# Relational graph message passing with LSTM gates, feed-forward block and node ranking

A Trainium2 kernel in raw Bass, and a series of changes to it. Each change is traced through the code, then its result is given.

The kernel normalises node features, runs a two-layer message network for two relations on PE, and stores scaled fp16 high and low halves of the messages through `stage` to the DRAM `table`. Gathered message rows then land in `ring`, DVE builds one-hot tiles in `onehot`, and PE accumulates each 128-node block in one of two `AG` banks. ACT copies the high half to `agg_hi` and DVE's `close()` adds the low half into one of eight `agg` slots. The Python list `steps_of` gives PE, ACT and DVE one order of block visits, dense work on the first blocks, gates, MLP, hidden layers and ranking. Semaphores such as `big_full`, `big_free`, `agg_full`, `agg_copied` and `agg_done` order buffers between engines.

## The inputs

The reference program's inputs, by name, type and shape:

~~~text
x: float32 [3125, 256]
src: int32 [100000]
dst: int32 [100000]
edge_type_2: int32 [100000]
L0_gnn_W_rel: float32 [2, 256, 256]
L0_gnn_b_rel: float32 [2, 256]
L0_gnn_W_ih: float32 [1024, 256]
L0_gnn_b_ih: float32 [1024]
L0_gnn_b_hh: float32 [1024]
L0_gnn_W1: float32 [128, 256]
L0_gnn_b1: float32 [128]
L0_gnn_W2: float32 [128, 128]
L0_gnn_b2: float32 [128]
L0_gnn_W3: float32 [256, 128]
L0_gnn_b3: float32 [256]
L0_ffn_attention_mask: float32 [8, 1, 1, 256]
L0_ffn_wr: float32 [256, 1]
L0_ffn_br: float32 [1]
L0_ffn_w1: float32 [256, 1024]
L0_ffn_b1: float32 [1024]
L0_ffn_w2: float32 [1024, 256]
L0_ffn_b2: float32 [256]
~~~

## The kernel

This version passes the check below. Parts that the changes do not touch are left out, as marked.

~~~python
from contextlib import ExitStack
import concourse.bass as bass
from concourse import mybir
ALU = mybir.AluOpType
ACT = mybir.ActivationFunctionType
AX = mybir.AxisListType
F32 = mybir.dt.float32
F16 = mybir.dt.float16
I32 = mybir.dt.int32
ds = bass.ds
P = 128
EPS = 1e-5
PAD_DST = 30000
def build(nc, x, src, dst, rel, w_rel_t, b_rel_col, b_rel_row, w_ih_t, b_ih_col, b_hh_col, w1_t, b1_col, w2_t, b2_col,
          w3_t, b3_row, wr_row, br_one, f1, f1_col, f2, f2_row, out):
    N, D = x.shape
    E = src.shape[0]
    H = f1.shape[1]
    KC = D // P
    HC = H // P
    NB = -(-N // P)
    NS = -(-NB // 4)
    LAST = N - (NB - 1) * P
    TE = -(-E // P)
    TC = -(-(TE + 4) // P)
    TW = TC * P
    RQ = 6
    QP = -(-(-(-TE // 4) + 1) // RQ) * RQ
    NSEL = max(1, int(0.5 * N)) - 1
    W = 2 * D
    HOT = 2
    A = 2 * NB
    PARTS = 2
    SLACK = 32.0
    GAP = 11.0
    GN = 512 // A
    GC = GN * A
    HG = -(-HOT * P // GN)
    CN = HG * GN
    MK = 4
    ML = -(-A // MK)
    CENTER = NB * P // 2
    OR = 4
    SCALE = 64.0
    MAX_TILES = 2048 // P
    AB = 8
    assert D == 256 and CENTER <= 2048 and NB * P < PAD_DST and 3 * TW <= NB * P and (QP + RQ) * 4 <= TW
    def blocks(s):
        return min(4, NB - 4 * s)
    with ExitStack() as ctx:
        def sb(name, shape, dt=F32):
            return ctx.enter_context(nc.sbuf_tensor(name, shape, dt))
        def sem(name):
            return ctx.enter_context(nc.semaphore(name))
        table = nc.dram_tensor("message_table", [2 * NB * P, W], F16).ap()
        X = sb("X", [P, NB, D])
        late = sb("late", [P, NB * D + 6 * 512 + HC * 512])
        Y = late[:, 0:NB * D].rearrange("p (t d) -> p t d", d=D)
        G = late[:, NB * D:NB * D + 6 * 512].rearrange("p (g n) -> p g n", g=6)
        big = late[:, NB * D + 6 * 512:NB * D + (6 + HC) * 512]
        counts = late[:, NB * D:].bitcast(F16)[:, 0:A * CN].rearrange("p (a n) -> p a n", a=A)
        ring = sb("ring", [P, RQ * 4 * W], F16)
        prep = ring[:, :].bitcast(F32)
        raw_i = ring[:, :].bitcast(I32)
        def pv(n, v=prep):
            return v[:, n * TW:(n + 1) * TW]
        prep_g = late[:, NB * D:NB * D + 6 * 512]
        src_i, dst_i, rel_i = pv(0, raw_i), pv(1, raw_i), pv(2, raw_i)
        dst_f, row_f = pv(3), pv(4)
        tmin_b, tmax_b = pv(5), pv(0, prep_g)
        up, down = pv(1, prep_g), pv(2, prep_g)
        tmp, keys_i, keys_i2 = dst_f, src_i, rel_i
        dst16 = sb("dst16", [P, TW], F16)
        iota_b = sb("iota_b", [P, 2, P], F16)
        rowT = sb("rowT", [P, TW], I32)
        rows4 = sb("rows4", [P, RQ * 4], I32)
        onehot = sb("onehot", [P, OR * 4 * P], F16)
        hT = big[:, :].rearrange("p (c n) -> p c n", c=HC)
        h1T = big[:, 0:2048].rearrange("p (r c n) -> p r c n", r=2, c=KC)
        stage = big[:, 2048:4096].bitcast(F16).rearrange("p (b t w) -> p b t w", b=2, t=4)
        w_all = sb("w_all", [P, NB * P])
        dstT = w_all[:, 2 * TW:3 * TW]
        mring = sb("mring", [P, 2, MK, W], F16)
        oh_row = sb("oh_row", [P, 4, P], F16)
        oh_key = sb("oh_key", [P, 4, GC], F16)
        iota16 = sb("iota16", [P, 512], F16)
        kb = w_all[:, 0:2 * TW].rearrange("p (t k) -> p t k", k=2)
        kb4 = sb("kb4", [P, 4, 2])
        fT = sb("fT", [P, KC, 512])
        aggT = sb("aggT", [P, KC, 512])
        hnT = G[:, 0:2, :]
        n2 = sb("n2", [P, 4, D])
        agg = sb("agg", [P, AB, D])
        agg_hi = sb("agg_hi", [P, D])
        diag = sb("diag", [P, 4, P])
        mflat = mring[:, :, :, :].rearrange("p b a w -> p (b a w)")
        diag_lists = mflat.bitcast(F32)[:, 0:2 * TC * P].rearrange("p (c n) -> p c n", n=P)
        junk = mflat.bitcast(mybir.dt.bfloat16)[:, 0:NB * P]
        WR = sb("WR", [P, 2, KC, D])
        WI = sb("WI", [P, KC, 3 * D])
        W1 = sb("W1", [P, KC, P])
        W2 = sb("W2", [P, P])
        W3 = sb("W3", [P, D])
        F1 = sb("F1", [P, KC, H])
        F2 = sb("F2", [P, HC, D])
        br_col = sb("br_col", [P, 4])
        br_row = sb("br_row", [1, 2 * D])
        bi = sb("bi", [P, 6])
        bh = sb("bh", [P, 6])
        bg = sb("bg", [P, 6])
        b1 = sb("b1", [P, 1])
        b2 = sb("b2", [P, 1])
        b3 = sb("b3", [P, D])
        wr = sb("wr", [P, D])
        br = sb("br", [P, 1])
        fb1 = sb("fb1", [P, HC])
        fb2 = sb("fb2", [P, D])
        ident = sb("ident", [P, P])
        ones = sb("ones", [P, P])
        zeros = sb("zeros", [P, 512], F16)
        iota = sb("iota", [P, P])
        pcol = sb("pcol", [P, 1])
        before = sb("before", [P, P])
        lo_g = sb("lo_g", [P, 2])
        nodes = sb("nodes", [P, HOT])
        tiles_of = sb("tiles_of", [P, HOT])
        st = sb("st", [P, 4, 6])
        mv = sb("mv", [P, NB, 2])
        ve = sb("ve", [P, NB])
        sd = sb("sd", [P, NB])
        rs = sb("rs", [P, NB])
        wcol = sb("wcol", [P, NB])
        tmm = sb("tmm", [P, 2, TC])
        rng = sb("rng", [P, 3])
        q_i = sb("q_i", [1, 2 * P], I32)
        q_f = sb("q_f", [1, 2 * P])
        q0, q1 = q_f[:, 64:128], q_f[:, P + 64:2 * P]
        h0, h1 = q_f[:, 0:64], q_f[:, P:P + 64]
        okv = sb("okv", [1, 40])
        pn = sb("pn", [1, 6, 64])
        pf = sb("pf", [1, 6, 64])
        plan = sb("plan", [1, 8, 64], I32)
        rank4 = sb("rank4", [P, NB, 3 + NS])
        rank = sb("rank", [P, NB])
        mw = sb("mw", [P, NB])
        AG = [ctx.enter_context(nc.psum_tensor(f"AG{i}", [P, 512], F32)) for i in range(2)]
        BIG = [ctx.enter_context(nc.psum_tensor(f"BIG{i}", [P, 512], F32)) for i in range(4)]
        SM = [ctx.enter_context(nc.psum_tensor(f"SM{i}", [P, 512], F32)) for i in range(2)]
        x_in = sem("x_in")
        edges_in = sem("edges_in")
        pads_set = sem("pads_set")
        weights_in = sem("weights_in")
        bias_ready = sem("bias_ready")
        scaled = sem("scaled")
        consts = sem("consts")
# ... lines 156 to 177 left out
        idx_seen = sem("idx_seen")
        gathered = [sem(f"gathered{i}") for i in range(RQ)]
        landed = sem("landed")
        released = sem("released")
# ... lines 182 to 192 left out
        out_done = sem("out_done")
        big_items, sm_items, at = [], [], {}
        def note(kind, key):
            lst = big_items if kind == "big" else sm_items
            at[(kind,) + key] = len(lst)
            lst.append(key)
        steps_of = []
        def tallies(s):
            old, step = 4 * s, 4 if s < NS - 1 else 4 * NS
            first = [((s, t, min(t + step, old)), 0.8 * step) for t in range(0, old, step)]
            return first + [((s, t, t + 1), 1.0 + 0.14 * t) for t in range(old, old + blocks(s))]
        def schedule():
            quad = 4.4
            def quads_before(node):
                return TE / 4 * (min(node, N) / N) ** 0.5
            fill = [([("counts", g)], 3 + 2.2 * (1 + quads_before(GN * g + GN) - quads_before(GN * g))) for g in range(HG)]
            fill += [([("dense", k)], 2.0) for k in range(ML)]
            left = []
            for s in range(NS + 1):
                w = blocks(s) / 4 if s < NS else 0
                v = blocks(s - 1) / 4 if s else 0
                for n, (ph, k, c) in enumerate((("gates", s, 14 * w), ("down0", s - 1, 7 * v), ("mlp", s, 11 * w),
                                                ("down1", s - 1, 7 * v), ("hidden0", s, 9 * w), ("rank", s, 2 * w),
                                                ("hidden1", s, 8 * w))):
                    if ph == "hidden1" and k < NS:
                        left = tallies(k)
                        share = sum(x[1] for x in left) / 6
                    now = []
                    spent = 0.0
                    while left and ph != "rank" and spent + left[0][1] / 2 < share:
                        spent += left[0][1]
                        now.append(("tally", left.pop(0)[0]))
                    if ph == "hidden0":
                        now += [("tally", x[0]) for x in left]
                        left = []
                    if 0 <= k < NS:
                        now.append((ph, k))
                    if now:
                        fill.append((now, c))
            now = 0.0
            landed_at, seen_at = [], []
            for b in range(NB):
                ends = [round(quads_before(max(b + k / PARTS, HOT) * P) - quads_before(HOT * P)) for k in range(PARTS + 1)]
                for part in range(PARTS):
                    while len(landed_at) <= ends[part]:
                        q = len(landed_at)
                        landed_at.append(max([landed_at[-1] if q else 0.0] + seen_at[q - RQ:q - RQ + 1] * (q >= RQ)) + quad)
                    spent = 0.0
                    while fill and b >= HOT:
                        bundle, c = fill[0]
                        must = part == 0 and b >= AB and any(("gates", (b - AB) // 4) in x[0] for x in fill)
                        ready = all(kind in ("counts", "dense", "tally") or 4 * s + blocks(s) <= b for kind, s in bundle)
                        if not must and (not ready or now + c > landed_at[ends[part]] + SLACK
                                         or b >= AB and spent + c / 2 > GAP):
                            break
                        steps_of.extend(fill.pop(0)[0])
                        now += c
                        spent += c
                    steps_of.append(("visit" if part == 0 else "more", b))
                    now += 1.0
                    while len(seen_at) < ends[part + 1]:
                        q = len(seen_at)
                        if len(landed_at) <= q:
                            landed_at.append(max([landed_at[-1]] + seen_at[q - RQ:q - RQ + 1] * (q >= RQ)) + quad)
                        now = max(now, landed_at[q]) + 0.9
                        seen_at.append(now)
            for x in fill:
                steps_of.extend(x[0])
        def order():
            def turn(s):
                for c in range(KC):
                    note("big", ("featT", s, c))
            turn(0)
            for s in range(NS):
                for r in range(2):
                    for m in range(KC):
                        note("big", ("L1", s, r, m))
                if s + 1 < NS:
                    turn(s + 1)
                for r in range(2):
# ... lines 273 to 307 left out
        def chunks(kind):
            return range(0, HC // 2) if kind == "hidden0" else range(HC // 2, HC)
        def pieces(kind, s):
            h = -(-blocks(s) // 2)
            return range(0, h) if kind == "down0" else range(h, blocks(s))
# ... lines 313 to 361 left out
        def _(pool):
# ... lines 363 to 368 left out
            nc.gpsimd.iota(pcol[:, :], pattern=[[1, 1]], base=0, channel_multiplier=1,
                           allow_small_or_imprecise_dtypes=True).then_inc(consts, 1)
            nc.gpsimd.memset(ones[:, :], 1.0).then_inc(consts, 1)
            nc.gpsimd.memset(zeros[:, :], 0.0).then_inc(consts, 1)
            nc.gpsimd.iota(up, pattern=[[1, TW]], base=0, channel_multiplier=0,
# ... lines 374 to 399 left out
            for k in range(2):
                pool.wait_ge(stored[k], 16 * NS)
            pos = pool.alloc_register("pos")
            col = pool.alloc_register("col")
# ... lines 404 to 422 left out
        def _(act):
# ... lines 424 to 436 left out
            def big(*key):
                n = at[("big",) + key]
                act.wait_ge(big_full, n + 1)
                return BIG[n % 4]
            def roots(n, lo, hi):
                act.wait_ge(var_ready, n)
                nc.scalar.activation(sd[:, lo:hi], ve[:, lo:hi], ACT.Sqrt).then_inc(std_ready, 1)
            def turn(s):
                for c in range(KC):
                    b = big("featT", s, c)
                    n = blocks(s) * P
                    nc.scalar.activation(fT[:, c, 0:n], b[:, 0:n], ACT.Copy).then_inc(big_free, 1)
# ... lines 449 to 453 left out
            for s in range(NS):
                n = blocks(s) * P
                for r in range(2):
                    for m in range(KC):
                        b = big("L1", s, r, m)
                        nc.scalar.activation(h1T[:, r, m, 0:n], b[:, 0:n], ACT.Relu,
                                             bias=br_col[:, 2 * r + m:2 * r + m + 1],
                                             scale=SCALE).then_inc(big_free, 1)
                if s + 1 < NS:
                    turn(s + 1)
# ... lines 464 to 483 left out
            def load_table(k):
                if k < ML:
                    if k >= 2:
                        act.wait_ge(m_used, k - 1)
                    n = min(MK, A - k * MK)
                    act.dma_start(mring[:, k % 2, 0:n, :],
                                  table[k * MK * P:(k * MK + n) * P, :].rearrange("(a p) w -> p a w", p=P)).then_inc(m_in[k % 2], 16)
            for k in range(2):
                act.wait_ge(stored[k], 16 * NS)
            load_table(0)
            load_table(1)
            act.wait_ge(bias_ready, 1)
            for kind, s in steps_of:
                n = 0 if kind in ("visit", "more", "counts", "dense", "tally") else blocks(s) * P
                if kind == "more":
                    act.wait_ge(agg_full, s + 1)
                    if s:
                        act.wait_ge(agg_done, s)
                    nc.scalar.activation(agg_hi[:, :], AG[s % 2][:, 0:D], ACT.Copy, scale=1 / SCALE).then_inc(agg_copied, 1)
                elif kind == "counts":
                    b = big("counts", s)
                    nc.scalar.activation(counts[:, :, s * GN:(s + 1) * GN].rearrange("p a n -> p n a"),
                                         b[:, 0:GC].rearrange("p (n a) -> p n a", a=A), ACT.Copy).then_inc(big_free, 1)
                elif kind == "dense":
                    load_table(s + 2)
                    if s == ML - 1:
                        for c in range(KC):
                            b = big("hotT", c)
                            nc.scalar.activation(fT[:, c, 0:HOT * P], b[:, 0:HOT * P], ACT.Copy, scale=1 / SCALE).then_inc(big_free, 1)
                elif kind == "gates":
                    for c in range(KC):
# ... lines 515 to 537 left out
                elif kind == "rank":
                    b = big("wrow", s)
                    nc.scalar.activation(w_all[:, 4 * s * P:4 * s * P + n], b[:, 0:n], ACT.Copy).then_inc(big_free, 1)
        @block.tensor
        def _(pe):
            def big(*key):
                n = at[("big",) + key]
                if n >= 4:
                    pe.wait_ge(big_free, n - 3)
                return BIG[n % 4]
            def sm(*key):
                n = at[("sm",) + key]
                if n >= 2:
                    pe.wait_ge(sm_free, n - 1)
                return SM[n % 2]
            def read(*key):
                pe.wait_ge(big_free, at[("big",) + key] + 1)
            def turn(name, s, tile):
                for c in range(KC):
                    b = big(name, s, c)
                    for j in range(blocks(s)):
                        last = nc.tensor.transpose(b[:, j * P:(j + 1) * P], tile(j)[:, c * P:(c + 1) * P], ident[:, :])
                    last.then_inc(big_full, 1)
            def feat(s):
                if s == 0:
                    pe.wait_ge(consts, N_CONSTS)
                pe.wait_ge(feat_ready, s + 1)
                turn("featT", s, lambda j: Y[:, 4 * s + j, :])
# ... lines 566 to 568 left out
            for s in range(NS):
                n = blocks(s) * P
                read("featT", s, KC - 1)
                for r in range(2):
                    for m in range(KC):
                        b = big("L1", s, r, m)
                        for k in range(KC):
                            last = nc.tensor.matmul(b[:, 0:n], WR[:, r, k, m * P:(m + 1) * P], fT[:, k, 0:n],
                                                    start=(k == 0), stop=(k == KC - 1))
                        last.then_inc(big_full, 1)
                if s + 1 < NS:
                    feat(s + 1)
                for r in range(2):
                    read("L1", s, r, KC - 1)
                    for j in range(blocks(s)):
                        b = sm("L2", s, r, j)
                        for k in range(KC):
                            nc.tensor.matmul(b[:, 0:D], h1T[:, r, k, j * P:(j + 1) * P], WR[:, r, k, :],
                                             start=(k == 0), stop=False)
                        nc.tensor.matmul(b[:, 0:D], ones[0:1, :], br_row[:, r * D:(r + 1) * D],
                                         start=False, stop=True).then_inc(sm_full, 1)
                if s == 1:
                    pe.wait_ge(lists_ready, 1)
                    for i in range(4):
                        b = big("lists", i)
                        for c in range(4 * (i % 2), min(4 * (i % 2) + 4, TC)):
                            last = nc.tensor.transpose(b[:, (c % 4) * P:(c % 4 + 1) * P],
                                                       (dst_f if i < 2 else row_f)[:, c * P:(c + 1) * P], ident[:, :])
                        last.then_inc(big_full, 1)
                    pe.wait_ge(diag_ready, 1)
                    for i in range(4):
                        b = big("spread", i)
                        for c in range(4 * (i % 2), min(4 * (i % 2) + 4, TC)):
                            last = nc.tensor.matmul(b[:, (c % 4) * P:(c % 4 + 1) * P], ones[:, :],
                                                    diag_lists[:, (i // 2) * TC + c, :], start=True, stop=True)
                        last.then_inc(big_full, 1)
                    pe.wait_ge(range_ready, 1)
                    b = sm("ranges")
                    nc.tensor.transpose(b[0:1, 0:P], rng[:, 0:1], ident[:, :])
                    nc.tensor.transpose(b[0:1, P:2 * P], rng[:, 1:2], ident[:, :])
                    nc.tensor.transpose(b[0:1, 2 * P:3 * P], rng[:, 2:3], ident[:, :]).then_inc(sm_full, 1)
            def phase(kind, s):
                nb = blocks(s)
# ... lines 612 to 625 left out
                elif kind == "mlp":
# ... lines 627 to 632 left out
                    b = big("W2", s)
                    nc.tensor.matmul(b[:, 0:n], W2[:, :], aggT[:, 0, 0:n], start=True, stop=True).then_inc(big_full, 1)
                    read("W2", s)
                    for j in range(nb):
# ... lines 637 to 675 left out
            def visit(b, release):
                p = pe.snap(pos, min_val=1, max_val=NB * QP)
                v = pe.snap(seen, min_val=1, max_val=NB * QP + NB)
                oplace = pe.snap((v % OR) * (4 * P), min_val=0, max_val=(OR - 1) * 4 * P)
                place = pe.snap(((p - 1) % RQ) * (4 * W), min_val=0, max_val=(RQ - 1) * 4 * W)
                pe.wait_ge(landed, p)
                pe.wait_ge(oh_ready, v)
                for j in range(4):
                    mm = nc.tensor.matmul(AG[b % 2][:, :], onehot[:, ds(oplace + j * P, P)], ring[:, ds(place + j * W, W)],
                                          start=False, stop=False, skip_group_check=True)
                    if release and j == 0:
                        mm.then_inc(released, 1)
                mm.then_inc(oh_used, 1)
                pe.reg_add(seen, seen, 1)
            def segment(b, rest):
                row = 6 if rest else 2
                more = pe.value_load(plan[0:1, row, b:b + 1], min_val=0, max_val=QP)
# ... lines 693 to 702 left out
                if rest:
                    nc.tensor.matmul(AG[b % 2][:, 0:2], zeros[:, 0:P], zeros[:, 0:2], start=False, stop=True,
                                     skip_group_check=True).then_inc(agg_full, 1)
            def count(g):
                visits = pe.value_load(plan[0:1, 5, g:g + 1], min_val=1, max_val=QP)
                b = big("counts", g)
                nc.tensor.matmul(b[:, 510:512], zeros[:, 0:P], zeros[:, 0:2], start=True, stop=False,
                                 skip_group_check=True)
                with pe.Fori(0, visits):
                    v = pe.snap(hot_seen, min_val=1, max_val=HG * QP + 1)
                    for h in range(2):
                        pe.wait_ge(hot_ready[h], v + h)
                        for j in (2 * h, 2 * h + 1):
                            mm = nc.tensor.matmul(b[:, 0:GC], oh_row[:, j, :], oh_key[:, j, :],
                                                  start=False, stop=False, skip_group_check=True)
                        mm.then_inc(hot_used[h], 1)
                    pe.reg_add(hot_seen, hot_seen, 1)
                nc.tensor.matmul(b[:, 510:512], zeros[:, 0:P], zeros[:, 0:2], start=False, stop=True,
                                 skip_group_check=True).then_inc(big_full, 1)
# ... lines 722 to 750 left out
        def _(dve):
            steps = [0]
            def step(ins):
                steps[0] += 1
                ins.then_inc(v_step, 1)
                dve.wait_ge(v_step, steps[0])
            def sm(*key):
                n = at[("sm",) + key]
                dve.wait_ge(sm_full, n + 1)
                return SM[n % 2]
            dve.wait_ge(consts, N_CONSTS - 1)
            nc.vector.tensor_scalar(ident[:, :], iota[:, :], pcol[:, :], None, ALU.is_equal).then_inc(consts, 1)
            nc.vector.tensor_scalar(before[:, :], iota[:, :], pcol[:, :], None, ALU.is_lt)
            dve.wait_ge(x_in, 16 * (len(range(0, NB - 1, 8)) + 1))
            for n, (a, z) in enumerate(((0, 4), (4, NB))):
                for t in range(a, z):
                    step(nc.vector.bn_stats(st[:, t % 4, :], X[:, t, :]))
                    last = nc.vector.bn_aggr(mv[:, t, :], st[:, t % 4, :])
                step(last)
                nc.vector.tensor_scalar(ve[:, a:z], mv[:, a:z, 1], EPS, None, ALU.add).then_inc(var_ready, 1)
                dve.wait_ge(std_ready, n + 1)
                step(nc.vector.reciprocal(rs[:, a:z], sd[:, a:z]))
                for s in range(0 if a == 0 else 1, 1 if a == 0 else NS):
                    for t in range(4 * s, 4 * s + blocks(s)):
                        last = nc.vector.tensor_scalar(Y[:, t, :], X[:, t, :], mv[:, t, 0:1], rs[:, t:t + 1],
                                                       ALU.subtract, ALU.mult)
                    last.then_inc(feat_ready, 1)
                if n == 0:
                    dve.wait_ge(weights_in, 16 * N_LOADS)
                    nc.vector.tensor_scalar(br_row[:, :], br_row[:, :], SCALE, None, ALU.mult)
                    nc.vector.tensor_scalar(br_col[:, :], br_col[:, :], SCALE, None, ALU.mult).then_inc(scaled, 1)
            dve.wait_ge(edges_in, 16 * N_EDGE_LOADS)
            nc.vector.tensor_copy(dst_f, dst_i)
            step(nc.vector.scalar_tensor_tensor(row_f, rel_i, float(NB * P), src_i, ALU.mult, ALU.add))
            step(nc.vector.tensor_reduce(tmm[:, 0, :], dst_f.rearrange("p (c e) -> p c e", c=TC), AX.X, ALU.min))
            nc.vector.tensor_reduce(tmm[:, 1, :], dst_f.rearrange("p (c e) -> p c e", c=TC), AX.X,
                                    ALU.max).then_inc(lists_ready, 1)
            dve.wait_ge(lists_ready, 1)
            dve.wait_ge(consts, N_CONSTS)
            for m in range(2):
                for c in range(TC):
                    last = nc.vector.tensor_scalar(diag_lists[:, m * TC + c, :], ident[:, :], tmm[:, m, c:c + 1], None, ALU.mult)
            last.then_inc(diag_ready, 1)
            def lows(s):
                for r in range(2):
                    k = 2 * s + r
                    for j in range(blocks(s)):
                        i = at[("sm", "L2", s, r, j)]
                        dve.wait_ge(hi_ready, sum(1 for x in sm_items[:i + 1] if x[0] == "L2"))
                        nc.vector.scalar_tensor_tensor(stage[:, k % 2, j, D:W], SM[i % 2][:, 0:D], 0.0,
                                                       stage[:, k % 2, j, 0:D], ALU.max,
                                                       ALU.subtract).then_inc(sm_free, 1)
            def make_plan():
                dve.wait_ge(big_free, at[("big", "spread", 3)] + 1)
                for k in range(HOT):
                    step(nc.vector.tensor_scalar(tmp, tmin_b, nodes[:, k:k + 1], None, ALU.is_le))
                    step(nc.vector.scalar_tensor_tensor(tmp, tmax_b, nodes[:, k:k + 1], tmp, ALU.is_ge, ALU.mult,
                                                        accum_out=tiles_of[:, k:k + 1]))
                nc.vector.tensor_reduce(rng[:, 2:3], tiles_of[:, :], AX.X, ALU.max)
# ... lines 810 to 858 left out
            def norm2(s):
# ... lines 860 to 867 left out
                step(last)
                nc.vector.tensor_scalar(ve[:, t0:t0 + nb], mv[:, t0:t0 + nb, 1], EPS, None, ALU.add).then_inc(var_ready, 1)
                dve.wait_ge(std_ready, 3 + s)
                step(nc.vector.reciprocal(rs[:, t0:t0 + nb], sd[:, t0:t0 + nb]))
# ... lines 872 to 877 left out
                for j in range(nb):
                    t = t0 + j
                    nc.vector.tensor_tensor(X[:, t, :], X[:, t, :], n2[:, j, :], ALU.add)
                    nc.vector.tensor_tensor_reduce(out=junk[:, j * D:(j + 1) * D], in0=n2[:, j, :], in1=wr[:, :], scale=1.0,
                                                   scalar=0.0, op0=ALU.mult, op1=ALU.add,
                                                   accum_out=wcol[:, t:t + 1]).then_inc(v_step, 1)
                steps[0] += nb
                dve.wait_ge(v_step, steps[0])
                step(nc.vector.tensor_scalar(wcol[:, t0:t0 + nb], wcol[:, t0:t0 + nb], br[:, :], None, ALU.add))
            def phase(kind, s):
                n = blocks(s) * P
                if kind == "gates":
                    if s == 0:
                        dve.wait_ge(big_free, at[("big", "aggT", s, KC - 1)] + 1)
                        nc.vector.tensor_tensor(aggT[:, :, 0:HOT * P], aggT[:, :, 0:HOT * P], fT[:, :, 0:HOT * P],
                                                ALU.add).then_inc(hot_added, 1)
                    dve.wait_ge(big_free, at[("big", "gate", s, 3)] + 1)
                    nc.vector.tensor_tensor(G[:, 0:2, 0:n], G[:, 0:2, 0:n], G[:, 2:4, 0:n], ALU.mult).then_inc(c_ready, 1)
                    dve.wait_ge(tc_ready, s + 1)
                    dve.wait_ge(big_free, at[("big", "gate", s, 5)] + 1)
                    nc.vector.tensor_tensor(hnT[:, :, 0:n], G[:, 4:6, 0:n], G[:, 2:4, 0:n], ALU.mult).then_inc(hn_ready, 1)
                elif kind == "mlp":
                    norm2(s)
# ... lines 901 to 907 left out
            dve.reg_mov(seen, 1)
            col = dve.alloc_register("dve_col")
            def ranks(s):
                nb = blocks(s)
                for j in range(nb):
                    last = nc.vector.tensor_scalar(diag[:, j, :], ident[:, :], wcol[:, 4 * s + j:4 * s + j + 1], None, ALU.mult)
                last.then_inc(diag_ready, 1)
            def tally(s, lo_t, hi_t):
                dve.wait_ge(big_free, at[("big", "wrow", s)] + 1)
                start, end = 4 * s * P, min(4 * s * P + blocks(s) * P, N)
                def count(t, k, lo, hi, op):
                    if hi > lo:
                        step(nc.vector.tensor_scalar(junk[:, lo:hi], w_all[:, lo:hi], wcol[:, t:t + 1], None, op,
                                                     ALU.add, accum_out=rank4[:, t, k:k + 1]))
                for t in range(lo_t, hi_t):
                    if t < 4 * s:
                        count(t, 3 + s, start, end, ALU.is_gt)
                    else:
                        a, z = t * P, min(t * P + P, N)
                        count(t, 0, 0, a, ALU.is_ge)
                        count(t, 1, a, end, ALU.is_gt)
                        step(nc.vector.scalar_tensor_tensor(junk[:, a:z], w_all[:, a:z], wcol[:, t:t + 1], before[:, 0:z - a],
                                                            ALU.is_equal, ALU.mult, accum_out=rank4[:, t, 2:3]))
            hot_seen = dve.alloc_register("dve_hot_seen")
            dve.sem_inc(hot_ready[1], 1)
            dve.reg_mov(hot_seen, 1)
            def count_visits(g):
                q = dve.value_load(plan[0:1, 4, g:g + 1], min_val=0, max_val=QP - 1)
                visits = dve.value_load(plan[0:1, 5, g:g + 1], min_val=1, max_val=QP)
                dve.reg_mul(col, q, 4)
                with dve.Fori(0, visits):
                    v = dve.snap(hot_seen, min_val=1, max_val=HG * QP + 1)
                    c = dve.snap(col, min_val=0, max_val=4 * QP)
                    dve.wait_ge(hot_ready[1], v)
                    nc.vector.tensor_copy(kb4[:, :, :], kb[:, ds(c, 4), :]).then_inc(kb_ready, 1)
                    dve.wait_ge(kb_ready, v)
                    for h in range(2):
                        dve.wait_ge(hot_used[h], v)
                        for j in (2 * h, 2 * h + 1):
                            nc.vector.tensor_scalar(oh_row[:, j, :], iota16[:, 0:P], kb4[:, j, 0:1], None, ALU.is_equal)
                            last = nc.vector.tensor_scalar(oh_key[:, j, :], iota16[:, 0:GC], kb4[:, j, 1:2],
                                                           float(-g * GC), ALU.subtract, ALU.is_equal)
                        last.then_inc(hot_ready[h], 1)
                    dve.reg_add(hot_seen, hot_seen, 1)
                    dve.reg_add(col, col, 4)
            def visit(b):
                v = dve.snap(seen, min_val=1, max_val=NB * QP + NB)
                c = dve.snap(col, min_val=0, max_val=4 * QP)
                place = dve.snap((v % OR) * (4 * P), min_val=0, max_val=(OR - 1) * 4 * P)
                dve.wait_ge(oh_used, v)
                nc.vector.tensor_tensor(onehot[:, ds(place, 4 * P)].rearrange("p (t n) -> p t n", n=P),
                                        dst16[:, ds(c, 4)].unsqueeze(2).broadcast_to([P, 4, P]),
                                        iota_b[:, b % 2, :].unsqueeze(1).broadcast_to([P, 4, P]),
                                        ALU.is_equal).then_inc(oh_ready, 1)
                dve.reg_add(seen, seen, 1)
            def nodes_of(b):
                if b < NB:
                    nc.vector.tensor_scalar(iota_b[:, b % 2, :], iota16[:, 0:P], float(b * P - CENTER), None,
                                            ALU.add).then_inc(nodes_ready, 1)
            def segment(b, rest):
                row = 6 if rest else 2
                if not rest:
                    q = dve.value_load(plan[0:1, 0, b:b + 1], min_val=0, max_val=QP - 1)
                    dve.reg_mul(col, q, 4)
                    dve.wait_ge(nodes_ready, b + 1)
                    visit(b)
                    close()
                    nodes_of(b + 1)
                    open_block.append(b)
                q2 = dve.value_load(plan[0:1, 7 if rest else 1, b:b + 1], min_val=0, max_val=QP)
                more = dve.value_load(plan[0:1, row, b:b + 1], min_val=0, max_val=QP)
                dve.reg_mul(col, q2, 4)
                with dve.If(more > 0):
                    with dve.Fori(0, more):
                        visit(b)
                        dve.reg_add(col, col, 4)
            open_block = []
            def close():
                while open_block:
                    b = open_block.pop()
                    dve.wait_ge(agg_copied, b + 1)
                    if b % 4 == 0 and b >= AB:
                        dve.wait_ge(big_full, at[("big", "aggT", (b - AB) // 4, KC - 1)] + 1)
                    nc.vector.scalar_tensor_tensor(agg[:, b % AB, :], AG[b % 2][:, D:W], 1 / SCALE, agg_hi[:, :], ALU.mult,
                                                   ALU.add).then_inc(agg_done, 1)
            nodes_of(0)
            step(nc.vector.memset(rank4[:, :, :], 0.0))
            for kind, s in steps_of:
                if kind == "gates" and open_block and open_block[0] < 4 * s + blocks(s):
                    close()
                if kind in ("visit", "more"):
                    segment(s, kind == "more")
# ... lines 1000 to 1003 left out
                elif kind != "dense":
                    phase(kind, s)
            step(nc.vector.tensor_reduce(rank[:, :], rank4[:, :, :], AX.X, ALU.add))
            step(nc.vector.scalar_tensor_tensor(mw[:, :], rank[:, :], float(NSEL), wcol[:, :], ALU.is_lt, ALU.mult))
            for t in range(NB):
                nc.vector.scalar_tensor_tensor(X[:, t, :], Y[:, t, :], mw[:, t:t + 1], X[:, t, :], ALU.mult,
                                               ALU.add).then_inc(out_ready, 1)
N_LOADS = 18
N_EDGE_LOADS = 9
N_CONSTS = 24
def kernel(**inputs):
# ... lines 1015 to 1018 left out
    D = a["x"].shape[1]
    def gates(w):
        return np.concatenate([w[0:D], w[2 * D:3 * D], w[3 * D:4 * D]])
    def cols(v):
        return v.reshape(-1, P).T
# ... lines 1024 to 1038 left out
    for name, v in laid.items():
        v = np.ascontiguousarray(v)
        arrays[f"in_{name}"] = v
        args.append(nc.dram_tensor(f"in_{name}", v.shape, mybir.dt.from_np(v.dtype), kind="ExternalInput").ap())
    args.append(nc.dram_tensor("out", a["x"].shape, F32, kind="ExternalOutput").ap())
# ... lines 1044 to 1047 left out
~~~

## The check

Each version is built for the chip and then run in the instruction-level simulator with its race detector on. The run must end, and the outputs must be finite and agree with the reference within bounds. A version can fail by a data race (a PSUM bank conflict among them), a semaphore race, a deadlock, NaN or inf, wrong values, a read of memory that it has not written, or a refusal by the build. The simulator fills memory that was never written with NaN and refuses most reads of bytes that still belong to an earlier tile.

## Change 1, to the kernel above

~~~diff
--- before.py
+++ after.py
@@ -105,6 +105,8 @@
         F2 = sb("F2", [P, HC, D])
         br_col = sb("br_col", [P, 4])
         br_row = sb("br_row", [1, 2 * D])
+        br16 = onehot[0:1, 0:4 * D].rearrange("p (h n) -> p h n", h=2)
+        ones16 = onehot[0:1, 4 * D:4 * D + P]
         bi = sb("bi", [P, 6])
         bh = sb("bh", [P, 6])
         bg = sb("bg", [P, 6])
@@ -140,7 +142,7 @@
         pn = sb("pn", [1, 6, 64])
         pf = sb("pf", [1, 6, 64])
         plan = sb("plan", [1, 8, 64], I32)
-        rank4 = sb("rank4", [P, NB, 3 + NS])
+        rank4 = sb("rank4", [P, NB, 4 + NS])
         rank = sb("rank", [P, NB])
         mw = sb("mw", [P, NB])
         AG = [ctx.enter_context(nc.psum_tensor(f"AG{i}", [P, 512], F32)) for i in range(2)]
@@ -242,7 +244,7 @@
                         bundle, c = fill[0]
                         must = part == 0 and b >= AB and any(("gates", (b - AB) // 4) in x[0] for x in fill)
                         ready = all(kind in ("counts", "dense", "tally") or 4 * s + blocks(s) <= b for kind, s in bundle)
-                        if not must and (not ready or now + c > landed_at[ends[part]] + SLACK
+                        if not must and (not ready or now + min(c, 10.0) > landed_at[ends[part]] + SLACK
                                          or b >= AB and spent + c / 2 > GAP):
                             break
                         steps_of.extend(fill.pop(0)[0])
@@ -585,7 +587,8 @@
                         for k in range(KC):
                             nc.tensor.matmul(b[:, 0:D], h1T[:, r, k, j * P:(j + 1) * P], WR[:, r, k, :],
                                              start=(k == 0), stop=False)
-                        nc.tensor.matmul(b[:, 0:D], ones[0:1, :], br_row[:, r * D:(r + 1) * D],
+                        nc.tensor.matmul(b[:, 0:D], ones16, br16[:, 0, r * D:(r + 1) * D], start=False, stop=False)
+                        nc.tensor.matmul(b[:, 0:D], ones16, br16[:, 1, r * D:(r + 1) * D],
                                          start=False, stop=True).then_inc(sm_full, 1)
                 if s == 1:
                     pe.wait_ge(lists_ready, 1)
@@ -971,9 +974,6 @@
                     dve.reg_mul(col, q, 4)
                     dve.wait_ge(nodes_ready, b + 1)
                     visit(b)
-                    close()
-                    nodes_of(b + 1)
-                    open_block.append(b)
                 q2 = dve.value_load(plan[0:1, 7 if rest else 1, b:b + 1], min_val=0, max_val=QP)
                 more = dve.value_load(plan[0:1, row, b:b + 1], min_val=0, max_val=QP)
                 dve.reg_mul(col, q2, 4)
@@ -981,6 +981,10 @@
                     with dve.Fori(0, more):
                         visit(b)
                         dve.reg_add(col, col, 4)
+                if not rest:
+                    close()
+                    nodes_of(b + 1)
+                    open_block.append(b)
             open_block = []
             def close():
                 while open_block:
~~~

The change feeds the L2 bias through two matmuls on `ones16` and `br16`, views of `onehot`, widens `rank4`, caps a cost in `schedule`, and moves `close()` and `nodes_of(b + 1)` behind the `Fori` loop. Two things are to be checked: whether `br16` and `ones16` hold the split bias and ones when L2 reads them, and whether the later `agg_done` leaves no circular wait.

`br16` covers columns 0 to 1023 of partition 0 of `onehot`, and `ones16` columns 1024 to 1151. Both names first exist in this diff, and its lines only define them and pass them to the two L2 matmuls as operands. The scaling line in DVE still stores to `br_row` alone.

The printed store into `onehot` is the `tensor_tensor` in DVE's `visit`, which `segment` drives from `plan`. `make_plan` waits for the drained `spread` items, and PE issues those under `if s == 1:`. PE's first L2 bias matmul is at `s = 0`, `r = 0`, `j = 0`. It reads all 128 columns of `ones16` and 256 of `br16` before any visit can write them. Both operands of that matmul are bytes that nothing has stored yet.

For the other place, `close()` of block b - 1 waits for `agg_copied` at b, which ACT raises at `("more", b - 1)`, earlier in `steps_of`. ACT asks for `agg_done` at b only at `("more", b)`, so no circle forms between DVE and ACT. The L2 read of `onehot` stops the kernel.

Verdict: it reads memory that it has not written, or goes out of bounds.

Result: the version read memory that it had not written, or went out of bounds.

~~~text
RuntimeError: Attempt to read data for sbuf tensor onehot (id: 13) accessed memory that's uninitialized
~~~

## Change 2, to the kernel above

~~~diff
--- before.py
+++ after.py
@@ -24,15 +24,15 @@
     TE = -(-E // P)
     TC = -(-(TE + 4) // P)
     TW = TC * P
-    RQ = 6
+    RQ = 8
     QP = -(-(-(-TE // 4) + 1) // RQ) * RQ
     NSEL = max(1, int(0.5 * N)) - 1
     W = 2 * D
-    HOT = 2
+    HOT = 1
     A = 2 * NB
     PARTS = 2
-    SLACK = 32.0
-    GAP = 11.0
+    SLACK = 20.0
+    GAP = 7.5
     GN = 512 // A
     GC = GN * A
     HG = -(-HOT * P // GN)
@@ -78,11 +78,15 @@
         hT = big[:, :].rearrange("p (c n) -> p c n", c=HC)
         h1T = big[:, 0:2048].rearrange("p (r c n) -> p r c n", r=2, c=KC)
         stage = big[:, 2048:4096].bitcast(F16).rearrange("p (b t w) -> p b t w", b=2, t=4)
+        assert HOT == 1 and A * CN // 2 + MK * W <= 6 * 512 + HC * 512 and MK * W == 2048
+        mring = big[:, 2048:4096].bitcast(F16).rearrange("p (b a w) -> p b a w", b=2, a=MK)
+        diag_lists = prep[:, 6 * TW:8 * TW].rearrange("p (c n) -> p c n", n=P)
         w_all = sb("w_all", [P, NB * P])
         dstT = w_all[:, 2 * TW:3 * TW]
-        mring = sb("mring", [P, 2, MK, W], F16)
-        oh_row = sb("oh_row", [P, 4, P], F16)
-        oh_key = sb("oh_key", [P, 4, GC], F16)
+        oh_hot = sb("oh_hot", [P, 4 * (P + GC)], F16)
+        oh_row = oh_hot[:, 0:4 * P].rearrange("p (t n) -> p t n", t=4)
+        oh_key = oh_hot[:, 4 * P:].rearrange("p (t n) -> p t n", t=4)
+        junk = oh_hot.bitcast(mybir.dt.bfloat16)
         iota16 = sb("iota16", [P, 512], F16)
         kb = w_all[:, 0:2 * TW].rearrange("p (t k) -> p t k", k=2)
         kb4 = sb("kb4", [P, 4, 2])
@@ -93,9 +97,6 @@
         agg = sb("agg", [P, AB, D])
         agg_hi = sb("agg_hi", [P, D])
         diag = sb("diag", [P, 4, P])
-        mflat = mring[:, :, :, :].rearrange("p b a w -> p (b a w)")
-        diag_lists = mflat.bitcast(F32)[:, 0:2 * TC * P].rearrange("p (c n) -> p c n", n=P)
-        junk = mflat.bitcast(mybir.dt.bfloat16)[:, 0:NB * P]
         WR = sb("WR", [P, 2, KC, D])
         WI = sb("WI", [P, KC, 3 * D])
         W1 = sb("W1", [P, KC, P])
@@ -105,6 +106,8 @@
         F2 = sb("F2", [P, HC, D])
         br_col = sb("br_col", [P, 4])
         br_row = sb("br_row", [1, 2 * D])
+        br16 = onehot[0:1, 0:4 * D].rearrange("p (h n) -> p h n", h=2)
+        ones16 = onehot[0:1, 4 * D:4 * D + P]
         bi = sb("bi", [P, 6])
         bh = sb("bh", [P, 6])
         bg = sb("bg", [P, 6])
@@ -140,7 +143,7 @@
         pn = sb("pn", [1, 6, 64])
         pf = sb("pf", [1, 6, 64])
         plan = sb("plan", [1, 8, 64], I32)
-        rank4 = sb("rank4", [P, NB, 3 + NS])
+        rank4 = sb("rank4", [P, NB, 4 + NS])
         rank = sb("rank", [P, NB])
         mw = sb("mw", [P, NB])
         AG = [ctx.enter_context(nc.psum_tensor(f"AG{i}", [P, 512], F32)) for i in range(2)]
@@ -242,7 +245,7 @@
                         bundle, c = fill[0]
                         must = part == 0 and b >= AB and any(("gates", (b - AB) // 4) in x[0] for x in fill)
                         ready = all(kind in ("counts", "dense", "tally") or 4 * s + blocks(s) <= b for kind, s in bundle)
-                        if not must and (not ready or now + c > landed_at[ends[part]] + SLACK
+                        if not must and (not ready or now + min(c, 10.0) > landed_at[ends[part]] + SLACK
                                          or b >= AB and spent + c / 2 > GAP):
                             break
                         steps_of.extend(fill.pop(0)[0])
@@ -585,7 +588,8 @@
                         for k in range(KC):
                             nc.tensor.matmul(b[:, 0:D], h1T[:, r, k, j * P:(j + 1) * P], WR[:, r, k, :],
                                              start=(k == 0), stop=False)
-                        nc.tensor.matmul(b[:, 0:D], ones[0:1, :], br_row[:, r * D:(r + 1) * D],
+                        nc.tensor.matmul(b[:, 0:D], ones16, br16[:, 0, r * D:(r + 1) * D], start=False, stop=False)
+                        nc.tensor.matmul(b[:, 0:D], ones16, br16[:, 1, r * D:(r + 1) * D],
                                          start=False, stop=True).then_inc(sm_full, 1)
                 if s == 1:
                     pe.wait_ge(lists_ready, 1)
@@ -777,7 +781,10 @@
                     last.then_inc(feat_ready, 1)
                 if n == 0:
                     dve.wait_ge(weights_in, 16 * N_LOADS)
-                    nc.vector.tensor_scalar(br_row[:, :], br_row[:, :], SCALE, None, ALU.mult)
+                    step(nc.vector.tensor_scalar(br_row[:, :], br_row[:, :], SCALE, None, ALU.mult))
+                    nc.vector.tensor_copy(ones16, ones[0:1, :])
+                    step(nc.vector.tensor_copy(br16[:, 0, :], br_row[:, :]))
+                    nc.vector.tensor_tensor(br16[:, 1, :], br_row[:, :], br16[:, 0, :], ALU.subtract)
                     nc.vector.tensor_scalar(br_col[:, :], br_col[:, :], SCALE, None, ALU.mult).then_inc(scaled, 1)
             dve.wait_ge(edges_in, 16 * N_EDGE_LOADS)
             nc.vector.tensor_copy(dst_f, dst_i)
@@ -917,16 +924,17 @@
                 start, end = 4 * s * P, min(4 * s * P + blocks(s) * P, N)
                 def count(t, k, lo, hi, op):
                     if hi > lo:
-                        step(nc.vector.tensor_scalar(junk[:, lo:hi], w_all[:, lo:hi], wcol[:, t:t + 1], None, op,
+                        step(nc.vector.tensor_scalar(junk[:, 0:hi - lo], w_all[:, lo:hi], wcol[:, t:t + 1], None, op,
                                                      ALU.add, accum_out=rank4[:, t, k:k + 1]))
                 for t in range(lo_t, hi_t):
                     if t < 4 * s:
                         count(t, 3 + s, start, end, ALU.is_gt)
                     else:
                         a, z = t * P, min(t * P + P, N)
-                        count(t, 0, 0, a, ALU.is_ge)
+                        count(t, 0, 0, min(a, NB * P // 2), ALU.is_ge)
+                        count(t, 3 + NS, NB * P // 2, a, ALU.is_ge)
                         count(t, 1, a, end, ALU.is_gt)
-                        step(nc.vector.scalar_tensor_tensor(junk[:, a:z], w_all[:, a:z], wcol[:, t:t + 1], before[:, 0:z - a],
+                        step(nc.vector.scalar_tensor_tensor(junk[:, 0:z - a], w_all[:, a:z], wcol[:, t:t + 1], before[:, 0:z - a],
                                                             ALU.is_equal, ALU.mult, accum_out=rank4[:, t, 2:3]))
             hot_seen = dve.alloc_register("dve_hot_seen")
             dve.sem_inc(hot_ready[1], 1)
~~~

The change sets `HOT` to 1 and `RQ` to 8, retunes `schedule`, moves `mring`, `diag_lists` and `junk` onto shared storage, and splits the L2 bias into fp16 halves in `onehot`. Two things are to be checked: whether table loads into `mring` are ordered against every use of `stage` and `hT`, and whether PE's last reads of `oh_row` and `oh_key` precede DVE's writes to `junk`.

`mring` and `stage` are the same 2048 columns of `big`. ACT calls `load_table(0)` only after `act.wait_ge(stored[k], 16 * NS)` for both halves; `k = 2 * s + r` uses each half NS times, so at that count every use has been stored out. `hT` overlaps `mring` from chunk 4 upward. `fill` lists counts, dense, then the phases, and `fill.pop(0)` keeps that order whatever the costs. A hidden item reaches ACT through `big_full`, behind PE's dense matmuls; the Trainium skill's TensorE page says MATMULs complete in program order. The loads and their reads are therefore over.

`junk` holds 4 * (P + GC) elements. With `A` at most 64, GC exceeds 448, giving over 2304; `count` now writes at most the larger of one group's 512 columns and `NB * P // 2`, which is at most 2048. DVE writes `junk` in `norm2` and `tally`, both behind gates 0. There DVE waits for `big_free` past `aggT`, whose transposes PE issues after the last `count`. PE has then finished with `oh_row` and `oh_key`.

Verdict: it passes the check.

Result: the version passed the check.

## Change 3, on top of change 2

~~~diff
--- before.py
+++ after.py
@@ -205,7 +205,7 @@
             first = [((s, t, min(t + step, old)), 0.8 * step) for t in range(0, old, step)]
             return first + [((s, t, t + 1), 1.0 + 0.14 * t) for t in range(old, old + blocks(s))]
         def schedule():
-            quad = 4.4
+            quad = 4.7
             def quads_before(node):
                 return TE / 4 * (min(node, N) / N) ** 0.5
             fill = [([("counts", g)], 3 + 2.2 * (1 + quads_before(GN * g + GN) - quads_before(GN * g))) for g in range(HG)]
@@ -979,9 +979,6 @@
                     dve.reg_mul(col, q, 4)
                     dve.wait_ge(nodes_ready, b + 1)
                     visit(b)
-                    close()
-                    nodes_of(b + 1)
-                    open_block.append(b)
                 q2 = dve.value_load(plan[0:1, 7 if rest else 1, b:b + 1], min_val=0, max_val=QP)
                 more = dve.value_load(plan[0:1, row, b:b + 1], min_val=0, max_val=QP)
                 dve.reg_mul(col, q2, 4)
@@ -989,6 +986,10 @@
                     with dve.Fori(0, more):
                         visit(b)
                         dve.reg_add(col, col, 4)
+                if not rest:
+                    close()
+                    nodes_of(b + 1)
+                    open_block.append(b)
             open_block = []
             def close():
                 while open_block:
~~~

The change raises `quad` to 4.7 in `schedule` and moves `close()`, `nodes_of(b + 1)` and the `open_block` append behind the `Fori` loop in DVE's `segment`. Two things are to be checked: whether no engine, in the resulting `steps_of` order, waits on an `agg_done` that itself depends on that engine's progress, and whether `nodes_of(b + 1)` writes an `iota_b` half that no remaining `visit` needs.

`agg_done` rises only in `close()`, which now follows the first-part loop of `segment(b, False)` and there closes block b - 1, unless a gates step has closed it before. To get there DVE needs `oh_used` for visits of block b and `agg_copied` at b. Those visits accumulate in `AG[b % 2]`, the bank of block b - 2, which was closed by the end of `segment(b - 1, False)`. ACT raised `agg_copied` to b at `("more", b - 1)`, ahead of `("visit", b)`. ACT asks for `agg_done` at b only at `("more", b)`, behind that visit. The `aggT` wait inside `close()` concerns a gates step that `must` places ahead of the block's own visit. `quad` only moves fill steps in one shared list, so every dependence points to an earlier entry.

`visit(b)` reads `iota_b[:, b % 2, :]`, while `nodes_of(b + 1)` writes the other half. That half's readers were the visits of b - 1, both parts already issued on DVE. The remaining part of b keeps its own half until `nodes_of(b + 2)`. `nodes_of(0)` to `nodes_of(b)` give `nodes_ready` the b + 1 that `segment` awaits.

Verdict: it passes the check.

Result: the version passed the check.

## Change 4, on top of change 2

~~~diff
--- before.py
+++ after.py
@@ -30,7 +30,7 @@
     W = 2 * D
     HOT = 1
     A = 2 * NB
-    PARTS = 2
+    PARTS = 3
     SLACK = 20.0
     GAP = 7.5
     GN = 512 // A
@@ -979,9 +979,6 @@
                     dve.reg_mul(col, q, 4)
                     dve.wait_ge(nodes_ready, b + 1)
                     visit(b)
-                    close()
-                    nodes_of(b + 1)
-                    open_block.append(b)
                 q2 = dve.value_load(plan[0:1, 7 if rest else 1, b:b + 1], min_val=0, max_val=QP)
                 more = dve.value_load(plan[0:1, row, b:b + 1], min_val=0, max_val=QP)
                 dve.reg_mul(col, q2, 4)
@@ -989,6 +986,10 @@
                     with dve.Fori(0, more):
                         visit(b)
                         dve.reg_add(col, col, 4)
+                if not rest:
+                    close()
+                    nodes_of(b + 1)
+                    open_block.append(b)
             open_block = []
             def close():
                 while open_block:
~~~

The change sets `PARTS` to 3, which alters the entries `schedule` puts in `steps_of`, and moves `close()`, `nodes_of(b + 1)` and the `open_block` append behind the `Fori` loop. Two things are to be checked: whether each block's quads are visited once and `agg_full` rises once per block across its `steps_of` entries, and whether the later `agg_done` still arrives before any engine needs it to proceed.

`steps_of.append(("visit" if part == 0 else "more", b))` runs for `PARTS` values of `part`, so each block now gets one `visit` and two `more` entries. `segment(b, True)` takes its start and count from `plan` rows 7 and 6 both times, so DVE walks the same quads twice, and PE's `if rest:` raises `agg_full` twice.

For block 0 the two entries are adjacent, because fill needs `b >= HOT`, which is 1. At the first, ACT waits for `agg_full` at 1 and copies `AG[0]` into `agg_hi`. At the second it waits for 1 again, already true, and `if s:` skips `agg_done`. A second Copy writes `agg_hi` with no wait on the first, and the Trainium skill's ScalarE page says that back-to-back ACTIVATEs overlap. DVE's `close()` for block 0 also needs only `agg_copied` at 1, so it may read during that write.

The later `agg_done` cannot help, since block 0 never waits for it. The doubled quads could spoil sums too, but those are compared only after the run; the unordered writes to `agg_hi` come first.

Verdict: it fails with a data race.

Result: the version failed with a data race.

~~~text
RaceCondition: Single-core race (core 0)
WRITE(agg_hi) without proper synchronization with prior op WRITE(agg_hi) which is Activation instruction #123, but this WRITE is only synchronized with Activation instructions through #120.
Prior Instruction I-718 : ACT Activation wait:S[agg_full]>=1 out=[dt.float32@agg_hi_set:[[256, 128], [1, 256]]] in=[dt.float32@AG0_set:[[512, 128], [1, 256]], 0, 0.015625, 0] func=ActivationFunctionType.Copy  update:S[agg_copied]++1
Current Instruction I-720 : ACT Activation wait:S[agg_full]>=1 out=[dt.float32@agg_hi_set:[[256, 128], [1, 256]]] in=[dt.float32@AG0_set:[[512, 128], [1, 256]], 0, 0.015625, 0] func=ActivationFunctionType.Copy  update:S[agg_copied]++1
~~~
